# A change to a kernel

A Trainium2 kernel in raw Bass for eight cores. Each change is traced through the code before it is run; then its result is given, and at the end why.

## The inputs

From the reference program:

~~~python
kernel_name = 'mk_hybrid_d1_jaxref_r4_8f8ef9'
~~~

The reference program's inputs, by name, type and shape, before any split over the cores:

~~~text
L0_attn_a_x: float32 [8, 1024, 256]
L0_attn_a_wq: float32 [256, 256]
L0_attn_a_wk: float32 [256, 256]
L0_attn_a_wv: float32 [256, 256]
L0_attn_a_wo: float32 [256, 256]
L0_attn_a_wg1: float32 [256, 128]
L0_attn_a_wg2: float32 [128, 256]
L0_attn_a_norm_w: float32 [256]
L0_attn_b_Wq: float32 [256, 256]
L0_attn_b_bq: float32 [256]
L0_attn_b_Wk: float32 [256, 256]
L0_attn_b_bk: float32 [256]
L0_attn_b_Wv: float32 [256, 256]
L0_attn_b_bv: float32 [256]
L0_attn_b_Wo: float32 [256, 256]
L0_attn_b_bo: float32 [256]
L0_ffn_w_gate: float32 [704, 256]
L0_ffn_w_up: float32 [704, 256]
L0_ffn_w_down: float32 [256, 704]
~~~

## The kernel

This version passes the check below. Parts that the changes do not touch are left out, as marked.

~~~python
import numpy as np
from contextlib import ExitStack
import concourse.bass as bass
from concourse import mybir
F32 = mybir.dt.float32
BF16 = mybir.dt.bfloat16
I32 = mybir.dt.int32
ALU = mybir.AluOpType
ACT = mybir.ActivationFunctionType
AX = mybir.AxisListType
P = 128
D = 256
KD = D // P
# ... lines 14 to 52 left out
        self.scale, self.inv, self.magic, self.out = scale, inv, magic, out
# ... lines 54 to 57 left out
class Quantiser:
    def __init__(self, nc, done, q):
        self.nc, self.done, self.q = nc, done, q
# ... lines 61 to 79 left out
    def divide(self, dve, j):
        q, p = self.q, j % 2
        dve.wait_ge(self.done[q.name + "_inv"], j + 1)
        self.nc.vector.tensor_tensor(blocks(q.data[:, p, :]), blocks(q.data[:, p, :]),
                                     spread(q.inv[:, p, :], q.n), ALU.mult).then_inc(self.done[q.name + "_normed"], 1)
# ... lines 85 to 89 left out
    def roundings(self, dve, j):
        q, p = self.q, j % 2
        dve.wait_ge(self.done[q.name + "_power"], j + 1)
        self.nc.vector.tensor_scalar(q.magic[:, p, :], q.magic[:, p, :], 1.0, ROUND, ALU.max,
                                     ALU.mult).then_inc(self.done[q.name + "_magic"], 1)
    def round_all(self, pool, j):
        q, p = self.q, j % 2
        pool.wait_ge(self.done[q.name + "_magic"], j + 1)
        self.nc.gpsimd.tensor_tensor(q.data[:, p, :], q.data[:, p, :], q.magic[:, p, :],
                                     ALU.add).then_inc(self.done[q.name + "_shifted"], 1)
# ... lines 100 to 102 left out
    def rescale(self, dve, j):
# ... lines 104 to 107 left out
        self.nc.vector.tensor_tensor(blocks(q.out[:, p, :]), blocks(q.data[:, p, :]),
                                     spread(q.scale[:, p, :], q.n), ALU.mult).then_inc(self.done[q.name + "q"], 1)
# ... lines 110 to 113 left out
class Front:
# ... lines 115 to 117 left out
        self.done, self.b = Sems(nc, ctx, tag), buffers
# ... lines 119 to 122 left out
        p, done = j % 2, self.done
# ... lines 124 to 128 left out
    def deviation(self, pool, j):
        p, done, rstd = j % 2, self.done, self.b["rstd"]
        pool.wait_ge(done["moments"], j + 1)
        self.nc.gpsimd.tensor_scalar(rstd[:, p, :], self.b["mv"][:, p, 1:2], EPS, None,
                                     ALU.add).then_inc(done["var_eps"], 1)
# ... lines 134 to 136 left out
    def normalise(self, dve, j):
        p, done = j % 2, self.done
# ... lines 139 to 141 left out
        self.nc.vector.tensor_scalar(self.b["xn"][:, p, :], self.x[:, j, :], self.b["mv"][:, p, 0:1],
                                     self.b["rstd"][:, p, :], ALU.subtract, ALU.mult).then_inc(done["xn"], 1)
# ... lines 144 to 147 left out
def in_slots(slot, first, end, unroll=2):
    for t in range(first, end):
        slot(t, t % unroll)
def ffn_phase(nc, mem, tag, tiles, weights, front, attention=None, stores=(), stored=None):
# ... lines 152 to 156 left out
    with ExitStack() as ctx:
        done = front.done
        def sb(name, shape, dt=F32):
            return ctx.enter_context(nc.sbuf_tensor(f"{tag}_{name}", shape, dt))
        def ps(name, shape, dt=F32):
            return ctx.enter_context(nc.psum_tensor(f"{tag}_{name}", shape, dt))
        def there(j):
            return 0 <= j < tiles
        ident, minus_half = mem["ident"], mem["minus_half"]
# ... lines 166 to 197 left out
        def _(sp):
            if proj:
                sp.wait_ge(attention["filled"], 2 * 16)
            for n, (to, source) in enumerate(stores):
                sp.wait_ge(done["x"], tiles * (n + 1) // len(stores))
# ... lines 203 to 206 left out
        def _(dve):
            V = nc.vector
            def gated(j, p):
# ... lines 210 to 213 left out
                V.tensor_tensor(halves(h[:, p, :]), up_ps[:, :, 0:HALF], halves(silu[:, p, :]),
                                ALU.mult).then_inc(done["h"], 1)
            def add_down(j):
                dve.wait_ge(done["down"], j + 1)
                V.tensor_tensor(x[:, j, :], x[:, j, :], down_ps, ALU.add).then_inc(done["x"], 1)
# ... lines 219 to 225 left out
            def project_normalise(c):
# ... lines 227 to 229 left out
                V.tensor_scalar(proj.xn[:, c % 2, :], x[:, c, :], proj.mv[:, c % 2, 0:1], proj.rstd[:, c % 2, :],
                                ALU.subtract, ALU.mult).then_inc(done["p_xn"], 1)
            def project_cosines(c):
# ... lines 233 to 236 left out
                V.tensor_tensor(out, both, proj.w["cos"][:, c, :].unsqueeze(1).to_broadcast(
                    [P, 2 * HEADS_B, DH]), ALU.mult).then_inc(done["p_cosq"], 1)
            def project_rope_sum(c):
                dve.wait_ge(done["p_sinq"], c + 1)
                V.tensor_tensor(proj.cosq[:, c % 2, :], proj.cosq[:, c % 2, :], proj.sinq[:, :],
                                ALU.add).then_inc(done["p_roped"], 1)
# ... lines 243 to 307 left out
        def _(pool):
            G = nc.gpsimd
            def project_deviation(c):
                pool.wait_ge(done["p_moments"], c + 1)
                G.tensor_scalar(proj.rstd[:, c % 2, :], proj.mv[:, c % 2, 1:2], EPS, None,
                                ALU.add).then_inc(done["p_var_eps"], 1)
# ... lines 314 to 328 left out
            def project_rope_sum(c):
                pool.wait_ge(done["p_cosq"], c + 1)
                pool.wait_ge(done["p_sinq"], c + 1)
                G.tensor_tensor(proj.cosq[:, c % 2, :], proj.cosq[:, c % 2, :], proj.sinq[:, :],
                                ALU.add).then_inc(done["p_roped"], 1)
# ... lines 334 to 361 left out
        def _(act):
            A = nc.scalar.activation
            def project_turned(c):
# ... lines 365 to 367 left out
                A(proj.xnT[:, :, :], proj.bank_turned(c, "x")[:, 0:KD, :], ACT.Copy).then_inc(done["p_xnT"], 1)
            def project_qk_out(c):
# ... lines 370 to 372 left out
                A(proj.qk[:, c % 2, :], proj.bank(c, "qk"), ACT.Copy).then_inc(done["p_qk_out"], 1)
            def project_v_out(c):
                act.wait_ge(done["p_v_mm"], c + 1)
                A(attention["V"][:, c, 0:HEADS_B * VW].rearrange("p (h n) -> p h n", n=VW)[:, :, 0:DH],
                  proj.by_head(proj.bank(c, "v")[:, 0:D]), ACT.Copy).then_inc(done["p_v_out"], 1)
            def copied(ap, a, n):
                first, end, step = PART_SLOTS[a][n]
# ... lines 380 to 392 left out
            def project_rows_out(t, n):
# ... lines 394 to 397 left out
                A(proj.rows_of(c, n), proj.rows_bank(c, n), ACT.Copy).then_inc(done["p_rows_s"], 1)
            def slot(t, p):
                if there(t + 1):
# ... lines 401 to 403 left out
                    A(halves(silu[:, 1 - p, :]), gate_ps[:, :, 0:HALF], ACT.Silu).then_inc(done["silu"], 1)
# ... lines 405 to 407 left out
                if there(t - 1):
# ... lines 409 to 412 left out
                    A(hqT[0:tail, 1 - p, HK - 1, :], hT_ps[0:tail, HK - 1, :],
                      ACT.Copy).then_inc(done["hqT"], 1)
                if there(t + 2):
# ... lines 416 to 418 left out
                    A(xqT[:, p, :, :], xT_ps, ACT.Copy).then_inc(done["xqT"], 1)
# ... lines 420 to 444 left out
        def _(pe):
# ... lines 446 to 451 left out
            def project_turn_rows(t, n):
# ... lines 453 to 456 left out
                before = proj.group_before(c, n)
                if before:
                    pe.wait_ge(done["p_rows_v" if proj.on_vector(*before) else "p_rows_s"], proj.emptied(*before))
                else:
                    pe.wait_ge(done["silu"], tiles)
                a, first = n // 2, n % 2 * HEADS_ROWS
# ... lines 463 to 482 left out
            def project_turn_x(c):
# ... lines 484 to 488 left out
                if proj.alone(c):
                    pe.wait_ge(done["silu"], tiles)
                    pe.wait_ge(done["h"], tiles)
# ... lines 492 to 495 left out
            def slot(t, p):
# ... lines 497 to 534 left out
                if there(t - 1):
                    pe.wait_ge(done["hqT"], t)
                    pe.wait_ge(done["xqT"], min(t + 3, tiles))
# ... lines 538 to 561 left out
BATCH, CHUNKS = 1, 8
CORES = 8
HEADS_A = 2
STATE_SCALE = (2.0 * P) ** -0.5
PI32 = float(np.float32(3.141592653589793))
PI_1 = 201.0 / 64.0
PI_2 = float(np.round((np.pi - PI_1) * 2.0 ** 22) / 2.0 ** 22)
PI_3 = float(np.pi - PI_1 - PI_2)
# ... lines 570 to 575 stand in the diff
PIECES = {slot: (slot + 1,) for slot in range(-1, 6)}
FIRST_TURN_SLOT = CHUNKS - 1
FFN_HK = -(-INNER // P)
WEIGHT_COLS = 2 * FFN_HK * D + KD * INNER
WEIGHT_PIECES = -(-WEIGHT_COLS // WEIGHT_PIECE)
TURN_GROUPS = {FIRST_TURN_SLOT: ([], [0, 1]), FIRST_TURN_SLOT + 1: ([2, 3], [4, 5]),
               FIRST_TURN_SLOT + 2: ([6, 7], [8])}
def weight_groups(held):
# ... lines 584 to 586 left out
    for t, wT in enumerate((wgT, wuT)):
        for r in range(0, FFN_HK, 2):
            blocks = [((t * FFN_HK + r + e) * D + k * P, P, tail if r + e == FFN_HK - 1 else P)
                      for k in range(KD) for e in range(2)]
            if r + 2 < FFN_HK:
                copies = [(P, lambda bank: bank.rearrange("p (k n) -> p k n", k=KD), wT[:, :, r * P:(r + 2) * P])]
            else:
                copies = [(P, lambda bank: bank.rearrange("p (k n) -> p k n", k=KD)[:, :, 0:P + tail],
                           wT[:, :, r * P:INNER])]
            groups.append((blocks, copies))
    first = 2 * FFN_HK * D
# ... lines 598 to 605 left out
def gla_phase(nc, mem, tag, tiles, w, loads, lent, held, attention, front):
    x = mem["x"]
    H2 = HEADS_A * P
    with ExitStack() as ctx:
        done = Sems(nc, ctx, tag)
        def sb(name, shape, dt=F32):
            return ctx.enter_context(nc.sbuf_tensor(f"{tag}_{name}", shape, dt))
        def ps(name, shape, dt=F32):
            return ctx.enter_context(nc.psum_tensor(f"{tag}_{name}", shape, dt))
        def there(j):
            return 0 <= j < tiles
        def hands_on(j):
            return j < tiles - 1
        ident, ident_b, minus_half = mem["ident"], mem["ident_b"], mem["minus_half"]
# ... lines 620 to 628 left out
        kk = sb("kk", [P, DEEP, H2])
        f = sb("f", [P, DEEP, H2])
        v = sb("v", [P, DEEP, H2])
        vb = sb("vb", [P, DEEP, H2], BF16)
# ... lines 633 to 636 left out
        turn = sb("turn", [P, DEEP, HEADS_A, P])
        delta = sb("delta", [P, DEEP, H2])
        qq = sb("qq", [P, DEEP, H2])
        prod = sb("prod", [P, DEEP, 2 * H2])
        qd = sb("qd", [P, DEEP, H2], BF16)
        qs = sb("qs", [P, DEEP, H2], BF16)
        ks = sb("ks", [P, DEEP, H2], BF16)
        att = sb("att", [P, DEEP, HEADS_A, P])
        kT = sb("kT", [P, DEEP, H2])
        ksT = sb("ksT", [P, DEEP, H2], BF16)
        o = sb("o", [P, DEEP, D])
        ostats = sb("ostats", [P, DEEP, 6])
        omv = sb("omv", [P, DEEP, 2])
        orstd = sb("orstd", [P, DEEP, 1])
# ... lines 651 to 656 stand in the diff
        mask = sb("mask", [P, NL, HEADS_A, P // 2], I32)
        eye2 = sb("eye2", [P, HEADS_A, P])
        WB = WEIGHT_COLS // FP4_BLOCK
        ffn_rows, spare = lent[:, 0:WEIGHT_COLS], lent[:, WEIGHT_COLS:]
        w_scale, w_inv = spare[:, 0:WB], spare[:, WB:2 * WB]
        w_magic = spare[:, 2 * WB:2 * WB + 2 * WEIGHT_PIECE].rearrange("p (a n) -> p a n", a=2)
# ... lines 663 to 666 left out
        score_ps = ps("score_ps", [P, 2, 512])
        u_ps = ps("u_ps", [P, 2, HEADS_A, P])
# ... lines 669 to 671 left out
        out_ps = bank0[:, :]
# ... lines 673 to 675 left out
        o_ps = bank6[:, 0, :].rearrange("p (h n) -> p h n", h=HEADS_A)
# ... lines 677 to 680 left out
        diag_ps = score_ps[:, 0, 0:H2].rearrange("p (h n) -> p h n", h=HEADS_A)
        def piece(n):
            first, end = n * WEIGHT_PIECE, min((n + 1) * WEIGHT_PIECE, WEIGHT_COLS)
            return slice(first, end), slice(first // FP4_BLOCK, end // FP4_BLOCK), end - first
        def weight_blocks(n):
            return ffn_rows[:, piece(n)[0]].rearrange("p (b e) -> p b e", e=FP4_BLOCK)
        def over_blocks(ap, n):
            blocks = piece(n)[1]
# ... lines 689 to 694 stand in the diff
            n = H2 >> i
            at = 2 * H2 - 2 * n
            return prod[:, p, at:at + n]
        def product_pairs(p, i):
            return products(p, i).rearrange("p (b a) -> p b a", a=2)
        phase = ctx.enter_context(ExitStack())
        block = phase.enter_context(nc.Block())
        @block.sync
        def _(sp):
            for dst, src, loaded in loads["first"]:
# ... lines 705 to 719 left out
        def _(dve):
# ... lines 721 to 729 left out
            def query(j, p):
                dve.wait_ge(done["sig"], j + 1)
                if j >= DEEP:
                    dve.wait_ge(done["diag"], j - DEEP + 1)
                V.scalar_tensor_tensor(q0[:, p, :], z_ps[:, 0:2, :].rearrange("p a n -> p (a n)"),
                                       STATE_SCALE, sig[:, p, :], ALU.mult,
                                       ALU.mult).then_inc(done["q0"], 1)
            def running_sums(j, p):
                dve.wait_ge(done["sign"], j + 1)
# ... lines 739 to 756 stand in the diff
                name, before = (("delta1", "theta"), ("delta2", "delta1"), ("delta", "delta2"))[n]
                dve.wait_ge(done[before], j + 1)
                V.scalar_tensor_tensor(delta[:, p, :], flat, -(PI_1, PI_2, PI_3)[n], delta[:, p, :],
                                       ALU.mult, ALU.add).then_inc(done[name], 1)
            def query_starts(j, p):
                dve.wait_ge(done["delta"], j + 1)
                V.tensor_tensor(qd[:, p, :], q0[:, p, :], delta[:, p, :], ALU.mult).then_inc(done["qd"], 1)
                dve.wait_ge(done["decay"], j + 1)
                if j >= DEEP:
                    dve.wait_ge(done["o_sum"], j - DEEP + 1)
                V.tensor_tensor(qq[:, p, :], q0[:, p, :], products(p, 0), ALU.mult).then_inc(done["qq0"], 1)
            def query_level(j, p, i):
                if i == 0:
                    dve.wait_ge(done["qq0"], j + 1)
                    V.tensor_tensor(qs[:, p, :], qq[:, p, :], delta[:, p, :],
                                    ALU.mult).then_inc(done["qs0"], 1)
                    return
                L = LEVELS[i - 1]
                dve.wait_ge(done["scores%d" % (i - 1)], j + 1)
                first = product_pairs(p, i - 1)[:, :, 0].unsqueeze(2).to_broadcast([P, H2 // 2 // L, L])
                second, second_s = (halves(ap[:, p, :], L)[:, :, 1, :] for ap in (qq, qs))
                V.tensor_tensor(second, second, first, ALU.mult)
                V.tensor_tensor(second_s, second_s, first, ALU.mult).then_inc(done["qs%d" % i], 1)
            def take_diagonal(j, p):
                dve.wait_ge(done["diag"], j + 1)
                if j == 0:
                    dve.wait_ge(done["eye"], HEADS_A)
                if j >= DEEP:
                    dve.wait_ge(done["o_sum"], j - DEEP + 1)
                V.tensor_tensor(att[:, p, :, :], diag_ps, eye2[:, :, :], ALU.mult).then_inc(done["att_diag"], 1)
            def take_level(j, p, i):
                L = LEVELS[i]
                if j == 0 and i == 0:
                    dve.wait_ge(done["mask"], 16)
                dve.wait_ge(done["scores%d" % i], j + 1)
                dve.wait_ge(done["att_diag" if i == 0 else "att%d" % (i - 1)], j + 1)
                V.copy_predicated(halves(att[:, p, :, :].rearrange("p h n -> p (h n)"), L)[:, :, 1, :],
                                  mask[:, i, :, :].rearrange("p h (b l) -> p (h b) l", l=L),
                                  level_ps(i).rearrange("p h (b l) -> p (h b) l", l=L)
                                  ).then_inc(done["att%d" % i], 1)
            def gate_output(j, p):
                dve.wait_ge(done["o_sum"], j + 1)
                dve.wait_ge(done["gate"], j + 1)
                if j >= DEEP:
                    dve.wait_ge(done["o_turned"], j - DEEP + 1)
                V.tensor_tensor(o[:, p, :], o_ps.rearrange("p a n -> p (a n)"), gate[:, p, :],
                                ALU.mult).then_inc(done["o"], 1)
                dve.wait_ge(done["o"], j + 1)
# ... lines 805 to 821 stand in the diff
                V.tensor_reduce(w_scale[:, piece(n)[1]], weight_blocks(n), AX.X, ALU.max,
                                apply_absolute_value=True).then_inc(done["w_amax"], 1)
            def weights_scales(n):
                dve.wait_ge(done["w_amax"], n + 1)
                b = piece(n)[1]
                V.tensor_scalar(w_scale[:, b], w_scale[:, b], 1.0 / 6.0, 1e-12, ALU.mult,
# ... lines 828 to 832 left out
            def weights_below_ties(n):
                dve.wait_ge(done["w_recip"], n + 1)
                b = piece(n)[1]
                V.tensor_scalar(w_inv[:, b], w_inv[:, b], BELOW_TIE, None, ALU.mult).then_inc(done["w_inv"], 1)
            def weights_divide(n):
                dve.wait_ge(done["w_inv"], n + 1)
                V.tensor_tensor(weight_blocks(n), weight_blocks(n), over_blocks(w_inv, n),
                                ALU.mult).then_inc(done["w_normed"], 1)
# ... lines 841 to 847 left out
            def weights_rescale(n):
                dve.wait_ge(done["w_rounded"], n + 1)
                V.tensor_tensor(weight_blocks(n), weight_blocks(n), over_blocks(w_scale, n),
                                ALU.mult).then_inc(done["w_quantised"], 1)
# ... lines 852 to 860 left out
            def next_front(t, *stages):
                j = t - tiles
# ... lines 863 to 872 left out
            def slot(t, p):
                nxt, p_next = there(t + 1), (p + 1) % DEEP
                now = there(t)
                late, p_late = there(t - 1), (p - 1) % DEEP
                last, p_last = there(t - 2), (p - 2) % DEEP
                next_front(t, "statistics")
                if late:
                    query_level(t - 1, p_late, 4)
                    take_level(t - 1, p_late, 3)
# ... lines 882 to 889 stand in the diff
                if there(t + 2):
                    statistics(t + 2, (p + 2) % DEEP)
                if late:
                    query_level(t - 1, p_late, 5)
                    take_level(t - 1, p_late, 4)
                if t > tiles:
                    gate_output(t - 2, p_last)
# ... lines 897 to 901 left out
                if now:
                    query_level(t, p, 1)
                    take_level(t, p, 0)
                weights(t, 4)
                if last and t <= tiles:
                    gate_output(t - 2, p_last)
# ... lines 908 to 917 stand in the diff
                if now:
                    query_level(t, p, 2)
                    take_level(t, p, 1)
                if nxt:
# ... lines 922 to 928 stand in the diff
                if nxt:
                    deltas(t + 1, p_next, 1)
                    deltas(t + 1, p_next, 2)
                if now:
                    query_level(t, p, 3)
                    take_level(t, p, 2)
                weights(t, "rescale")
                if nxt:
                    query_starts(t + 1, p_next)
                    query_level(t + 1, p_next, 0)
            dve.wait_ge(loads["ident"], 16)
# ... lines 940 to 946 stand in the diff
            front.x_rows.rescale(dve, front.READY - 1)
        @block.gpsimd
        def _(pool):
            G = nc.gpsimd
            def constants():
                for kept in loads["pads"]:
                    G.memset(kept, 0.0).then_inc(done["zeroed"], 1)
                G.memset(minus_half[:], -0.5).then_inc(done["made"], 1)
                G.memset(ones[:], 1.0).then_inc(done["made"], 1)
                G.memset(minus_one[:], -1.0).then_inc(done["made"], 1)
                G.memset(mem["ones_row"][:], 1.0).then_inc(done["made"], 1)
                G.memset(turns[:], 0.0).then_inc(done["made"], 1)
                G.memset(state[:], 0.0).then_inc(done["made"], 1)
                G.memset(state_s[:], 0.0).then_inc(done["made"], 1)
                pool.wait_ge(loads["ident"], 16)
                G.tensor_copy(ident_b[:], ident[:]).then_inc(done["made"], 1)
            def key_products(j, p, i):
                pool.wait_ge(done["decay" if i == 1 else "prod%d" % (i - 1)], j + 1)
                pairs = product_pairs(p, i - 1)
                G.tensor_tensor(products(p, i), pairs[:, :, 0], pairs[:, :, 1],
                                ALU.mult).then_inc(done["prod%d" % i], 1)
            def key_starts(j, p):
                pool.wait_ge(done["delta"], j + 1)
                pool.wait_ge(done["kk"], j + 1)
                if j >= DEEP:
                    pool.wait_ge(done["k_turned"], j - DEEP + 1)
                G.tensor_tensor(ks[:, p, :], kk[:, p, :], delta[:, p, :], ALU.mult).then_inc(done["ks0"], 1)
            def key_level(j, p, i):
                L = LEVELS[i - 1]
                pool.wait_ge(done["scores%d" % (i - 1)], j + 1)
                second = product_pairs(p, i - 1)[:, :, 1].unsqueeze(2).to_broadcast([P, H2 // 2 // L, L])
                first, first_s = (halves(ap[:, p, :], L)[:, :, 0, :] for ap in (kk, ks))
                G.tensor_tensor(first, first, second, ALU.mult)
                G.tensor_tensor(first_s, first_s, second, ALU.mult).then_inc(done["ks%d" % i], 1)
            def minus_root(j, p, name, spread, out, shift, moments):
                pool.wait_ge(done[moments], j + 1)
                G.tensor_scalar(out[:, p, :], spread[:, p, 1:2], EPS, None,
                                ALU.add).then_inc(done["%s_eps" % name], 1)
# ... lines 985 to 990 left out
                G.tensor_scalar(shift[:, p, :], spread[:, p, 0:1], out[:, p, :], -1.0, ALU.mult,
                                ALU.mult).then_inc(done[name], 1)
# ... lines 993 to 996 left out
            def weights_shift(n):
                pool.wait_ge(done["w_magic"], n + 1)
                c, magic = piece(n)[0], w_magic[:, n % 2, 0:piece(n)[2]]
                G.tensor_tensor(ffn_rows[:, c], ffn_rows[:, c], magic, ALU.add).then_inc(done["w_shifted"], 1)
# ... lines 1001 to 1009 left out
            def slot(t, p):
                nxt, p_next = there(t + 1), (p + 1) % DEEP
                now = there(t)
                late, p_late = there(t - 1), (p - 1) % DEEP
                last, p_last = there(t - 2), (p - 2) % DEEP
# ... lines 1015 to 1055 left out
        def _(act):
            A = nc.scalar.activation
            def keys_out(j, p):
                act.wait_ge(done["k_turned"], j + 1)
                if j >= DEEP:
                    act.wait_ge(done["state_sums"], j - DEEP + 1)
                A(kT[:, p, :], kT_ps, ACT.Copy)
                A(ksT[:, p, :], ksT_ps, ACT.Copy).then_inc(done["kT"], 1)
            def normalise(j, p):
# ... lines 1065 to 1067 left out
                A(xn[:, p, :], x[:, j, :], ACT.Identity, bias=shift[:, p, :],
                  scale=rstd[:, p, :]).then_inc(done["xn"], 1)
            def normalise_output(j, p):
                act.wait_ge(done["orstd"], j + 1)
                A(o[:, p, :], o[:, p, :], ACT.Identity, bias=oshift[:, p, :],
                  scale=orstd[:, p, :]).then_inc(done["on"], 1)
            def weights_roundings(n):
# ... lines 1075 to 1078 left out
                A(magic, magic, ACT.Relu, bias=minus_one[:, :]).then_inc(done["w_over"], 1)
                act.wait_ge(done["w_over"], n + 1)
                A(magic, magic, ACT.Copy, bias=ROUND, scale=ROUND).then_inc(done["w_magic"], 1)
            def normed_out(j, p):
# ... lines 1083 to 1085 left out
                A(xnT[:, p, :, :], xT_ps, ACT.Copy).then_inc(done["xnT"], 1)
            def gates(j, p):
                act.wait_ge(done["z"], j + 1)
                if j >= DEEP:
                    act.wait_ge(done["k_turned"], j - DEEP + 1)
                    act.wait_ge(done["ks%d" % NL], j - DEEP + 1)
                A(kk[:, p, :], z_ps[:, 2:4, :].rearrange("p a n -> p (a n)"),
                  ACT.Sigmoid).then_inc(done["kk"], 1)
# ... lines 1094 to 1097 left out
                act.wait_ge(done["kk"], j + 1)
                if j >= DEEP:
                    act.wait_ge(done["decay"], j - DEEP + 1)
                A(f[:, p, :], kk[:, p, :], ACT.Copy, bias=1.0, scale=-1.0).then_inc(done["f"], 1)
# ... lines 1102 to 1104 left out
                if j >= 2:
                    act.wait_ge(done["turn"], j - 1)
                A(sign[:, j % 2, :], f[:, p, :], ACT.Sign, bias=minus_half[:, :]).then_inc(done["sign"], 1)
                act.wait_ge(done["sign"], j + 1)
                A(flip[:, p, :], sign[:, j % 2, :], ACT.Square).then_inc(done["turns_sign"], 1)
                act.wait_ge(done["turns_sign"], j + 1)
                A(flip[:, p, :], flip[:, p, :], ACT.Copy, bias=1.0, scale=-2.0).then_inc(done["flip"], 1)
            def values_out(j, p):
                act.wait_ge(done["vg"], j + 1)
                if j >= DEEP:
                    act.wait_ge(done["state_sums"], j - DEEP + 1)
                    act.wait_ge(done["g2"], j - DEEP + 1)
                A(g1[:, p, :], g1_ps, ACT.Copy).then_inc(done["g1"], 1)
                A(v[:, p, :], v_ps, ACT.Copy).then_inc(done["v"], 1)
                act.wait_ge(done["v"], j + 1)
                A(vb[:, p, :], v[:, p, :], ACT.Copy).then_inc(done["vb"], 1)
            def output_gate(j, p):
# ... lines 1122 to 1124 left out
                A(gate[:, p, :], g2_ps, ACT.Sigmoid).then_inc(done["gate"], 1)
            def angles(j, p):
                act.wait_ge(done["turn"], j + 1)
                if j >= DEEP:
                    act.wait_ge(done["ks%d" % NL], j - DEEP + 1)
                    act.wait_ge(done["qs%d" % NL], j - DEEP + 1)
                A(delta[:, p, :], turn[:, p, :, :].rearrange("p a n -> p (a n)"), ACT.Copy,
                  scale=PI32).then_inc(done["theta"], 1)
            def output_out(j, p):
                act.wait_ge(done["o_turned"], j + 1)
                if j == 0:
                    act.wait_ge(loads["gla"]["out"], 2 * 16)
                if j >= DEEP:
                    act.wait_ge(done["out"], j - DEEP + 1)
# ... lines 1139 to 1144 stand in the diff
                    last = A(target, form(turn_banks[n % 2]), ACT.Copy)
                last.then_inc(done["w_moved"], 1)
            def slot(t, p):
                nxt, p_next = there(t + 1), (p + 1) % DEEP
                now = there(t)
# ... lines 1150 to 1161 stand in the diff
                    values_out(t + 1, p_next)
                if there(t + 2):
# ... lines 1164 to 1175 stand in the diff
                    for n in before:
                        weights_out(n)
# ... lines 1178 to 1183 stand in the diff
            def turn_x(j, p):
                pe.wait_ge(done["xn"], j + 1)
                if j == 0:
                    pe.wait_ge(loads["ident"], 16)
                if j >= 5:
                    pe.wait_ge(done["x"], j - 4)
                for k in range(KD):
                    last = nc.tensor.transpose(xT_ps[:, k, :], xn[:, p, k * P:(k + 1) * P], ident[:, :])
                last.then_inc(done["x_turned"], 1)
            def diagonal(j, p):
                pe.wait_ge(done["qd"], j + 1)
                pe.wait_ge(done["ks0"], j + 1)
                pe.wait_ge(done["kk"], j + 1)
                if j >= 1:
                    pe.wait_ge(done["att%d" % (LATE - 1)], j)
                for hd in range(HEADS_A):
                    s = slice(hd * P, (hd + 1) * P)
                    mm(diag_ps[:, hd, :], kk[:, p, s], q0[:, p, s], start=True, stop=False)
                    last = mm(diag_ps[:, hd, :], ks[:, p, s], qd[:, p, s], start=False, stop=True)
                last.then_inc(done["diag"], 1)
            def scores(j, p, i):
                L = LEVELS[i]
                if i == LATE:
                    if j >= 1:
                        pe.wait_ge(done["att%d" % (NL - 1)], j)
                else:
# ... lines 1210 to 1215 stand in the diff
                    mm(out, kk[:, p, s], halves(qq[:, p, s], L)[:, :, 1, :], start=True, stop=False)
                    last = mm(out, ks[:, p, s], halves(qs[:, p, s], L)[:, :, 1, :], start=False, stop=True)
                last.then_inc(done["scores%d" % i], 1)
            def turn_keys(j, p):
                pe.wait_ge(done["ks%d" % NL], j + 1)
                if j == 0:
                    pe.wait_ge(done["made"], MADE)
                if j >= 1:
                    pe.wait_ge(done["kT"], j)
                for hd in range(HEADS_A):
                    s = slice(hd * P, (hd + 1) * P)
                    nc.tensor.transpose(kT_ps[:, s], kk[:, p, s], ident[:, :])
                    last = nc.tensor.transpose(ksT_ps[:, s], ks[:, p, s], ident_b[:, :])
                last.then_inc(done["k_turned"], 1)
            def outputs(j, p):
                pe.wait_ge(done["qs%d" % NL], j + 1)
                pe.wait_ge(done["att%d" % (NL - 1)], j + 1)
                pe.wait_ge(done["v"], j + 1)
                if j >= 1:
                    pe.wait_ge(done["oT"], j)
                    pe.wait_ge(done["state"], j)
                for hd in range(HEADS_A):
                    s = slice(hd * P, (hd + 1) * P)
                    mm(o_ps[:, hd, :], att[:, p, hd, :], v[:, p, s], start=True, stop=False)
                    mm(o_ps[:, hd, :], qq[:, p, s], state[:, j % BATCH, hd, :], start=False, stop=False)
                    last = mm(o_ps[:, hd, :], qs[:, p, s], state_s[:, j % BATCH, hd, :], start=False,
                              stop=True)
                last.then_inc(done["o_sum"], 1)
# ... lines 1244 to 1253 stand in the diff
                    pe.wait_ge(loads["gla"]["qk"], 2 * 16)
                pe.wait_ge(done["xnT"], j + 1)
                if j >= 1:
                    pe.wait_ge(done["q0"], j)
                for n in range(4):
                    for k in range(KD):
                        last = mm(z_ps[:, n, :], w["qk"][:, n // 2, k, (n % 2) * P:(n % 2 + 1) * P],
                                  xnT[:, p, k, :], start=k == 0, stop=k == KD - 1)
                last.then_inc(done["z"], 1)
            def project_v(j, p):
# ... lines 1264 to 1267 left out
                for k in range(KD):
                    mm(v_ps, xnT[:, p, k, :], w["v"][:, k, :], start=k == 0, stop=k == KD - 1)
                for k in range(KD):
                    last = mm(g1_ps, w["g1"][:, k, :], xnT[:, p, k, :], start=k == 0, stop=k == KD - 1)
                last.then_inc(done["vg"], 1)
            def project_gate(j, p):
                pe.wait_ge(done["v"], j + 1)
                mm(g2_ps, g1[:, p, :], w["g2"][:, :], start=True, stop=True).then_inc(done["g2"], 1)
            def turn_output(j, p):
                pe.wait_ge(done["on"], j + 1)
                for k in range(KD):
                    last = nc.tensor.transpose(oT_ps[:, k, :], o[:, p, k * P:(k + 1) * P], ident[:, :])
                last.then_inc(done["o_turned"], 1)
            def project_output(j, p):
# ... lines 1282 to 1289 stand in the diff
                    pe.wait_ge(done["q0"], tiles)
                if n == 1:
                    pe.wait_ge(done["gate"], tiles)
                if n >= 2:
                    pe.wait_ge(done["w_moved"], n - 1)
                for at, (first, cols, kept) in enumerate(groups[n][0]):
                    last = nc.tensor.transpose(turn_banks[n % 2][0:cols, at * P:at * P + kept],
                                               ffn_rows[0:kept, first:first + cols], ident[0:kept, 0:kept])
                last.then_inc(done["w_turned"], 1)
            def slot(t, p):
                nxt, p_next = there(t + 1), (p + 1) % DEEP
                now = there(t)
                late, p_late = there(t - 1), (p - 1) % DEEP
                last, p_last = there(t - 2), (p - 2) % DEEP
                before, after = TURN_GROUPS.get(t, ([], []))
                if now:
                    diagonal(t, p)
                if late:
                    scores(t - 1, p_late, 4)
                if now:
                    scores(t, p, 0)
                if last:
                    outputs(t - 2, p_last)
                if late:
# ... lines 1314 to 1321 stand in the diff
                    project_v(t + 1, p_next)
                if late:
                    scores(t - 1, p_late, 6)
                if there(t + 2):
                    turn_x(t + 2, (p + 2) % DEEP)
                if nxt:
# ... lines 1328 to 1333 stand in the diff
                    turn_output(t - 2, p_last)
                if late and hands_on(t - 1):
                    turn_keys(t - 1, p_late)
                if last:
                    project_output(t - 2, p_last)
                if now:
                    scores(t, p, 3)
                for n in after:
                    turn_weights(n)
            in_slots(slot, -2, tiles + 2, DEEP)
# ... lines 1344 to 1346 left out
TILES_B = 8
SEQ = TILES_B * P
HALF_TILES = TILES_B // 2
SLOTS = 6
ROWS = SLOTS * DH
PART_SLOTS = (((0, 6, 2), (1, 4, 2), (5, 6, 1)), ((3, 6, 1), (1, 3, 1), (0, 1, 1)))
SHARED_SLOTS = (4, 1)
HEADS_ROWS = 8
ROW_GROUPS = 2 * HEADS_B // HEADS_ROWS
SCALE_B = DH ** -0.5
GROUP = 4
GROUPS = HEADS_B // GROUP
QHALF = 512
VW = DH + 1
# ... lines 1361 to 1364 left out
PHASES = [(qh, g) for qh in range(2) for g in range(GROUPS)]
# ... lines 1366 to 1374 left out
EARLY_UNITS = UNITS_END[0] + 3 * len(phase_units(1)) // 4
# ... lines 1376 to 1382 left out
def step_cost(m):
    ph, kt = STEPS[m]
    first = max(0, kt * P - PHASES[ph][0] * QHALF)
    return STEP_WEIGHT * GROUP * (2 * (QHALF - first) + P * (kt * P >= PHASES[ph][0] * QHALF))
def schedule():
    u, first, ends = EARLY_UNITS, [], [0]
# ... lines 1389 to 1423 left out
MISC_USES = misc_uses()
def misc_before(use, n):
    at = [u[0:2] for u in MISC_USES].index((use, n))
    return MISC_USES[at - 1][2:] if at else None
class Projection:
    def __init__(self, sb, ps, done, attention):
        self.w, self.done = attention["w"], done
# ... lines 1431 to 1446 left out
    def bank(self, c, use):
# ... lines 1448 to 1458 left out
    def copies(self, c, a, n):
        first, end, step = PART_SLOTS[a][n]
# ... lines 1461 to 1479 left out
    def rows_of(self, c, n):
        a, first = n // 2, n % 2 * HEADS_ROWS
        heads = slice(first, first + HEADS_ROWS)
        if a == 0:
            at = c % HALF_TILES * P
            return self.rows[0][0:ROWS, c // HALF_TILES, heads, at:at + P]
        return self.rows[1][0:ROWS, heads, c * P:(c + 1) * P]
def attention_phase(nc, mem, tag, attention, front):
    x = mem["x"]
    w, QT, KT, V = (attention[n] for n in ("w", "QT", "KT", "V"))
    with ExitStack() as ctx:
        done = Sems(nc, ctx, tag)
        def sb(name, shape, dt=F32):
            return ctx.enter_context(nc.sbuf_tensor(f"{tag}_{name}", shape, dt))
        def ps(name, shape, dt=F32):
            return ctx.enter_context(nc.psum_tensor(f"{tag}_{name}", shape, dt))
        ident, ident_b = mem["ident"], mem["ident_b"]
# ... lines 1497 to 1504 left out
        att = sb("att", [P, TILES_B, D])
# ... lines 1506 to 1528 left out
        def _(dve):
# ... lines 1530 to 1550 left out
            def divide_half(ph):
# ... lines 1552 to 1556 left out
                VE.tensor_tensor(
# ... lines 1558 to 1560 left out
                    ALU.mult).then_inc(done["att"], 1)
            def add_output(c):
                dve.wait_ge(done["out"], c + 1)
                VE.tensor_tensor(x[:, c, :], x[:, c, :], out_bank(c), ALU.add).then_inc(done["x_sum"], 1)
# ... lines 1565 to 1592 left out
        def _(pool):
            for c in range(TILES_B):
# ... lines 1595 to 1600 left out
                nc.gpsimd.tensor_tensor(x[:, c, :], x[:, c, :], w["bo"][:, :], ALU.add).then_inc(done["x"], 1)
        @block.scalar
        def _(act):
            A = nc.scalar.activation
            def take_half(ph):
# ... lines 1606 to 1608 left out
                A(OT[:, :], OT_ps[:, :], ACT.Copy).then_inc(done["OT"], 1)
            def rows_out(ph):
# ... lines 1611 to 1613 left out
                A(max_rows[:, :], misc_max, ACT.Copy).then_inc(done["max_rows"], 1)
            def turned_out(c):
# ... lines 1616 to 1618 left out
                A(attT[:, c % 2, :, :], turn_bank(c)[:, 0:D].rearrange("p (k t) -> p k t", t=P),
                  ACT.Copy).then_inc(done["attT"], 1)
            rows_out(0)
            for m, (ph, s) in enumerate(STEPS):
                cs = first_query(m)
                for hh in range(GROUP):
                    if hh == 2 and s == 0 and ph > 0:
                        take_half(ph - 1)
                    act.wait_ge(done["scores"], GROUP * m + hh + 1)
                    if m >= 2:
                        act.wait_ge(done["weighted"], m - 1)
                    A(PT[:, m % 2, hh, cs:QHALF], ST[:, (GROUP * m + hh) % SCORE_RING, cs:QHALF],
                      ACT.Exp, scale=SCALE_B).then_inc(done["exp"], 1)
# ... lines 1632 to 1639 left out
        def _(pe):
            mm = nc.tensor.matmul
            def max_unit(u):
                ph, i, hh, half = UNITS[u]
                keys, masked = unit_keys(i, half)
                at, k_first = i % HALF_TILES * P, half * QHALF
# ... lines 1646 to 1654 left out
            def wait_misc(use, n):
                before = misc_before(use, n)
                if before:
                    pe.wait_ge(done[before[0]], before[1])
# ... lines 1659 to 1663 left out
            def scores(m, hh):
                ph, kt = STEPS[m]
                qh, g = PHASES[ph]
                cs = first_query(m)
                if kt == 0 and hh == 0:
                    pe.wait_ge(done["max_in"], 16 * (ph + 1))
                n = GROUP * m + hh
                if n >= SCORE_RING:
                    pe.wait_ge(done["exp"], n - SCORE_RING + 1)
                h = g * GROUP + hh
                diag = kt * P >= qh * QHALF
                last = mm(ST[:, n % SCORE_RING, cs:QHALF], KT[:, h, kt * P:(kt + 1) * P],
                          QT[:, qh, h, cs:QHALF], start=True, stop=not diag)
                if diag:
                    last = mm(ST[:, n % SCORE_RING, cs:cs + P], ident_b[:, :], w["mask_k"][:, :],
                              start=False, stop=True)
                last.then_inc(done["scores"], 1)
            def weigh(m):
# ... lines 1682 to 1687 left out
                for hh in range(GROUP):
                    at = (g * GROUP + hh) * VW
# ... lines 1690 to 1698 left out
            def turn_output(c):
                pe.wait_ge(done["att"], GROUPS * (c // HALF_TILES + 1))
                if c < HALF_TILES:
                    wait_misc("turn", c)
# ... lines 1703 to 1761 left out
def hybrid_block(nc, x_in, out, a, b, f, consts):
    HK = -(-INNER // P)
    tail = INNER - (HK - 1) * P
    with ExitStack() as ctx:
        def sb(name, shape, dt=F32):
            return ctx.enter_context(nc.sbuf_tensor(name, shape, dt))
# ... lines 1768 to 1790 left out
                     "V": sb("att_V", [P, TILES_B, (HEADS_B - 1) * VW + VCOLS]),
# ... lines 1792 to 1799 left out
        with ExitStack() as first_half:
# ... lines 1801 to 1814 left out
            first = [(mem["ident"][:], consts["ident"], ident_loaded), (x[:, 0:2, :], by_tile[:, 0:2, :], x_loaded[0])]
# ... lines 1816 to 1845 left out
    after = np.triu(np.ones((P, P), np.float32), 1) * MASKED
# ... lines 1847 to 1889 left out
~~~

## The check

Each version is built for the chip and then run in the instruction-level simulator with its race detector on. The run must end, and the outputs must be finite and agree with the reference within bounds. A version can fail by a data race, a semaphore race, a deadlock, NaN or inf, wrong values, a read of memory that it has not written, or a refusal by the build. The simulator fills memory that was never written with NaN and refuses most reads of bytes that still belong to an earlier tile. The race detector takes semaphore waits and drains, with what follows from them, as order. Queue order serves between TensorE's matmuls and transposes, except in the row-tile case below; on another engine it does not order a compute instruction's write after an earlier compute instruction's read, whatever the distance. It also counts as data races, when nothing orders them, two engines on one PSUM bank and 32-partition quadrant, reads included; two matmuls from different row tiles of one tiling mode into one bank and quadrant; and two Pool instructions in which different Q7 cores both read or both write the same 16 partitions, the cores being counted from each operand's start partition. A wait on an engine's compute instruction covers its earlier compute instructions. Most reads of SBUF or PSUM bytes last written under another tensor's name are refused, padding included.

## Change 1, to the kernel above

~~~diff
--- before.py
+++ after.py
@@ -570,6 +570,7 @@
 LEVELS = [1, 2, 4, 8, 16, 32, 64]
 NL = len(LEVELS)
 LATE = 4
+DIRECT = (5, 6)
 MADE = 8
 DEEP = 3
 WEIGHT_PIECE = 640
@@ -651,6 +652,7 @@
         oT = sb("oT", [P, DEEP, KD, P])
         state = sb("state", [P, BATCH, HEADS_A, P])
         state_s = sb("state_s", [P, BATCH, HEADS_A, P], BF16)
+        faded = sb("faded", [P, 2, HEADS_A, P])
         turns = sb("turns", [P, BATCH, HEADS_A])
         ones = sb("ones", [P, P])
         minus_one = sb("minus_one", [P, 1])
@@ -689,6 +691,11 @@
             return ap[:, blocks].unsqueeze(2).to_broadcast([P, blocks.stop - blocks.start, FP4_BLOCK])
         def level_ps(i):
             return score_ps[:, int(i >= LATE), 0:H2 // 2].rearrange("p (h n) -> p h n", h=HEADS_A)
+        def direct_blocks(i):
+            L = LEVELS[i]
+            at = (LEVELS[i] - LEVELS[DIRECT[0]]) * HEADS_A
+            bank = score_ps[:, 1, at:at + HEADS_A * L].rearrange("p (h n) -> p h n", h=HEADS_A)
+            return [(first, bank[first:first + L, :, :]) for first in range(0, P, 2 * L)]
         def halves(ap, L):
             return ap.rearrange("p (b a l) -> p b a l", a=2, l=L)
         def products(p, i):
@@ -739,18 +746,18 @@
                 if j == 0:
                     dve.wait_ge(done["made"], MADE)
                 if j >= 1:
-                    dve.wait_ge(done["turns"], j)
+                    dve.wait_ge(done["turn"], j)
                 for hd in range(HEADS_A):
+                    before = turn[:, (p - 1) % DEEP, hd, P - 1:P] if j >= 1 else turns[:, j % BATCH, hd:hd + 1]
                     last = V.tensor_tensor_scan(turn[:, p, hd, :], sign[:, j % 2, hd * P:(hd + 1) * P],
-                                                ones[:, :], turns[:, j % BATCH, hd:hd + 1], ALU.add,
-                                                ALU.mult)
+                                                ones[:, :], before, ALU.add, ALU.mult)
                 last.then_inc(done["turn"], 1)
             def decays(j, p):
-                dve.wait_ge(done["turn"], j + 1)
-                V.tensor_copy(turns[:, j % BATCH, :], turn[:, p, :, P - 1]).then_inc(done["turns"], 1)
                 dve.wait_ge(done["flip"], j + 1)
                 if j >= DEEP:
-                    dve.wait_ge(done["state"], j - DEEP + 1)
+                    dve.wait_ge(done["k_turned"], j - DEEP + 1)
+                if j > DEEP:
+                    dve.wait_ge(done["faded"], j - DEEP)
                 V.tensor_tensor(products(p, 0), flip[:, p, :], f[:, p, :], ALU.mult).then_inc(done["decay"], 1)
             def deltas(j, p, n):
                 flat = turn[:, p, :, :].rearrange("p a n -> p (a n)")
@@ -805,17 +812,6 @@
                 V.bn_stats(ostats[:, p, :], o[:, p, :]).then_inc(done["ostats"], 1)
                 dve.wait_ge(done["ostats"], j + 1)
                 V.bn_aggr(omv[:, p, :], ostats[:, p, :]).then_inc(done["omoments"], 1)
-            def next_state(j, p):
-                dve.wait_ge(done["state_sums"], j + 1)
-                for s, kept in ((0, state), (1, state_s)):
-                    for hd in range(HEADS_A):
-                        last = V.scalar_tensor_tensor(
-                            kept[:, j % BATCH, hd, :], kept[:, j % BATCH, hd, :],
-                            products(p, NL)[:, hd:hd + 1], u_ps[:, s, hd, :], ALU.mult, ALU.add)
-                last.then_inc(done["state"], 1)
-            def add_output(j):
-                dve.wait_ge(done["out"], j + 1)
-                V.tensor_tensor(x[:, j, :], x[:, j, :], out_ps, ALU.add).then_inc(done["x"], 1)
             def weights_largest(n):
                 if n in loads["rows"]:
                     dve.wait_ge(*loads["rows"][n])
@@ -882,8 +878,6 @@
                 if nxt:
                     query(t + 1, p_next)
                 weights(t, 0)
-                if there(t - 3):
-                    add_output(t - 3)
                 if now:
                     take_diagonal(t, p)
                 weights(t, 1)
@@ -908,10 +902,7 @@
                 next_front(t, 2, 3)
                 if late:
                     query_level(t - 1, p_late, 6)
-                    take_level(t - 1, p_late, 5)
                 weights(t, 5)
-                if last and hands_on(t - 2):
-                    next_state(t - 2, p_last)
                 next_front(t, 4, 5)
                 if nxt:
                     decays(t + 1, p_next)
@@ -922,7 +913,6 @@
                     deltas(t + 1, p_next, 0)
                 if late:
                     query_level(t - 1, p_late, 7)
-                    take_level(t - 1, p_late, 6)
                 next_front(t, 6)
                 if t > tiles:
                     front.x_rows.rescale(dve, t - tiles - 1)
@@ -940,7 +930,6 @@
             for hd in range(HEADS_A):
                 V.tensor_copy(eye2[:, hd, :], ident[:, :]).then_inc(done["eye"], 1)
             in_slots(slot, -2, tiles + 2, DEEP)
-            add_output(tiles - 1)
             dve.wait_ge(loads["masks"], 2 * 16)
             for n, name in enumerate(("mask_q", "mask_k")):
                 V.tensor_copy(attention["w"][name][:], loads["score_masks"][:, n, :])
@@ -1139,6 +1128,28 @@
                 for k in range(KD):
                     last = A(oT[:, p, k, :], oT_ps[:, k, :], ACT.Copy, scale=w["norm"][:, k:k + 1])
                 last.then_inc(done["oT"], 1)
+            def output_added(j):
+                act.wait_ge(done["out"], j + 1)
+                A(x[:, j, :], out_ps, ACT.Copy).then_inc(done["x"], 1)
+            def fade_state(j, p):
+                act.wait_ge(done["prod%d" % NL], j + 1)
+                act.wait_ge(done["state"], j)
+                for s, kept in ((0, state), (1, state_s)):
+                    for hd in range(HEADS_A):
+                        last = A(faded[:, s, hd, :], kept[:, 0, hd, :], ACT.Copy,
+                                 scale=products(p, NL)[:, hd:hd + 1])
+                last.then_inc(done["faded"], 1)
+            def next_state(j):
+                act.wait_ge(done["state_sums"], j + 1)
+                act.wait_ge(done["o_sum"], j + 1)
+                A(state[:, 0, :, :], u_ps[:, 0, :, :], ACT.Copy)
+                A(state_s[:, 0, :, :], u_ps[:, 1, :, :], ACT.Copy).then_inc(done["state"], 1)
+            def take_direct(j, p, i):
+                L = LEVELS[i]
+                act.wait_ge(done["scores%d" % i], j + 1)
+                for first, bank in direct_blocks(i):
+                    last = A(att[first:first + L, p, :, first + L:first + 2 * L], bank, ACT.Copy)
+                last.then_inc(done["att%d" % i], 1)
             def weights_out(n):
                 act.wait_ge(done["w_turned"], n + 1)
                 for rows, form, target in groups[n][1]:
@@ -1150,12 +1161,16 @@
                 late, p_late = there(t - 1), (p - 1) % DEEP
                 last, p_last = there(t - 2), (p - 2) % DEEP
                 before, after = TURN_GROUPS.get(t, ([], []))
+                if there(t - 3):
+                    output_added(t - 3)
                 if t == FIRST_TURN_SLOT + 2:
                     for n in before:
                         weights_out(n)
                 if nxt:
                     gates(t + 1, p_next)
                     angles(t + 1, p_next)
+                if late:
+                    take_direct(t - 1, p_late, 5)
                 if there(t + 2):
                     normalise(t + 2, (p + 2) % DEEP)
                 if nxt:
@@ -1164,12 +1179,18 @@
                     normed_out(t + 2, (p + 2) % DEEP)
                 if nxt:
                     output_gate(t + 1, p_next)
+                if late:
+                    take_direct(t - 1, p_late, 6)
                 if last:
                     normalise_output(t - 2, p_last)
+                if last and hands_on(t - 2):
+                    next_state(t - 2)
                 for n in PIECES.get(t, ()):
                     weights_roundings(n)
                 if last:
                     output_out(t - 2, p_last)
+                if late and t - 1 >= 1 and hands_on(t - 1):
+                    fade_state(t - 1, p_late)
                 if late and hands_on(t - 1):
                     keys_out(t - 1, p_late)
                 if t != FIRST_TURN_SLOT + 2:
@@ -1178,6 +1199,7 @@
                 for n in after:
                     weights_out(n)
             in_slots(slot, -2, tiles + 2, DEEP)
+            output_added(tiles - 1)
         @block.tensor
         def _(pe):
             mm = nc.tensor.matmul
@@ -1210,6 +1232,15 @@
                     pe.wait_ge(done["att_diag" if i == 0 else "att%d" % (i - 1)], j + 1)
                 pe.wait_ge(done["qs%d" % i], j + 1)
                 pe.wait_ge(done["ks%d" % i], j + 1)
+                if i in DIRECT:
+                    for first, bank in direct_blocks(i):
+                        for hd in range(HEADS_A):
+                            k = slice(hd * P + first, hd * P + first + L)
+                            q = slice(k.stop, k.stop + L)
+                            mm(bank[:, hd, :], kk[:, p, k], qq[:, p, q], start=True, stop=False)
+                            last = mm(bank[:, hd, :], ks[:, p, k], qs[:, p, q], start=False, stop=True)
+                    last.then_inc(done["scores%d" % i], 1)
+                    return
                 for hd in range(HEADS_A):
                     s = slice(hd * P, (hd + 1) * P)
                     out = level_ps(i)[:, hd, :].rearrange("p (b l) -> p b l", l=L)
@@ -1244,10 +1275,16 @@
             def state_sums(j, p):
                 pe.wait_ge(done["kT"], j + 1)
                 pe.wait_ge(done["vb"], j + 1)
+                if j >= 1:
+                    pe.wait_ge(done["faded"], j)
                 for hd in range(HEADS_A):
                     s = slice(hd * P, (hd + 1) * P)
-                    mm(u_ps[:, 0, hd, :], kT[:, p, s], v[:, p, s], start=True, stop=True)
-                    last = mm(u_ps[:, 1, hd, :], ksT[:, p, s], vb[:, p, s], start=True, stop=True)
+                    mm(u_ps[:, 0, hd, :], kT[:, p, s], v[:, p, s], start=True, stop=j == 0)
+                    if j > 0:
+                        mm(u_ps[:, 0, hd, :], ident[:, :], faded[:, 0, hd, :], start=False, stop=True)
+                    last = mm(u_ps[:, 1, hd, :], ksT[:, p, s], vb[:, p, s], start=True, stop=j == 0)
+                    if j > 0:
+                        last = mm(u_ps[:, 1, hd, :], ident[:, :], faded[:, 1, hd, :], start=False, stop=True)
                 last.then_inc(done["state_sums"], 1)
             def project_qk(j, p):
                 if j == 0:
@@ -1282,8 +1319,8 @@
                 pe.wait_ge(done["oT"], j + 1)
                 pe.wait_ge(done["xnT"], min(j + 5, tiles))
                 for k in range(KD):
-                    last = mm(out_ps, oT[:, p, k, :], w["o"][:, k, :], start=k == 0, stop=k == KD - 1)
-                last.then_inc(done["out"], 1)
+                    mm(out_ps, oT[:, p, k, :], w["o"][:, k, :], start=k == 0, stop=False)
+                mm(out_ps, ident[:, :], x[:, j, :], start=False, stop=True).then_inc(done["out"], 1)
             def turn_weights(n):
                 if n == 0:
                     pe.wait_ge(done["w_quantised"], WEIGHT_PIECES)
@@ -1314,8 +1351,6 @@
                     scores(t - 1, p_late, 5)
                 for n in before:
                     turn_weights(n)
-                if last and hands_on(t - 2):
-                    state_sums(t - 2, p_last)
                 if now:
                     scores(t, p, 1)
                 if nxt:
@@ -1328,6 +1363,8 @@
                     project_gate(t + 1, p_next)
                 if now:
                     scores(t, p, 2)
+                if last and hands_on(t - 2):
+                    state_sums(t - 2, p_last)
                 if there(t + 2):
                     project_qk(t + 2, (p + 2) % DEEP)
                 if last:
~~~

### Trace

1. Hunks in order.
- `DIRECT = (5, 6)` is added.
- `faded` [P,2,2,128] F32 is added, 2048 bytes per partition.
- `direct_blocks` slices score_ps bank 1.
- `running_sums` seeds from the previous `turn` slot. `decays` drops the `turns` copy and swaps its `state` wait for `k_turned` and `faded`.
- DVE loses `next_state`, `add_output` and `take_level` 5 and 6.
- ACT gains `output_added`, `fade_state`, `next_state` and `take_direct`.
- PE gains block scores for levels 5 and 6, identity matmuls into u_ps and out_ps, and a later `state_sums`.

2. `direct_blocks` geometry. For i=5, L=32 and at=0, so columns 0:64 are used, with blocks first=0 and 64. For i=6, L=64 and at=(64-32)*2=64, so columns 64:192, with first=0 only. Output partitions are 0:32, 64:96 and 0:64, starting at legal column-tile positions. lhsT is `kk[:, p, k]` [128,L] and rhs [128,L], giving out [L,L]. For hd=1, first=64, i=5, k is 192:224 and q is 224:256, the second half of that block. K is 128 throughout, so there is one row tile.

3. Do the `start=True` matmuls harm open groups? The Trainium skill's PSUM page states that `first_mm` clears bits over the bank and the written quadrants, not data. Each hd group is closed by its ks/qs matmul before the next start, so nothing half-summed is hit.

4. Bank 1 of score_ps: PE against readers. Level 4 is read by DVE, and `scores` 5 waits `att4` at j+1. `scores` 6 waits `att5`, which ACT increments after its last block copy. The next tile's level 4 waits `att6` (`done["att%d" % (NL - 1)]`). No two engines meet there.

5. `take_direct` writes att[0:32, 32:64], att[64:96, 96:128], then att[0:64, 64:128]: key rows and query columns of the same pairs the mask selected. It follows `att4` through scores5. `outputs` waits `att6`, covering both ACT writes. `take_diagonal` for j>=3 waits `o_sum`, which is after them. Shapes [L,2,L] agree on both sides.

6. `running_sums`. At j=1 the seed is turn[:,0,hd,127:128] after a wait on `turn` >= 1. Slot p is rewritten at j=3; the scan that read slot 0 as a seed was j=1, and the wait `turn` >= 3 covers it. ACT `angles(0)` read that slot before producing sign(3), which DVE waits for. In the printed code `deltas` writes delta, not `turn`, so the carried value is intact. At j=0 `turns` comes from the memset behind `made`.

7. `decays`. Which readers of prod must finish? products(p,0) is columns 0:256. Pool readers finish before `ks7`, hence before `k_turned`. DVE readers `qq0` and level 1 are followed by DVE waits on `scores` of later levels. products(p,7) is now read by ACT only for tiles 1 to 6. For j=4, `faded` >= 1 means tile 1, which is exactly slot 4-3. For j=3, tile 0 is never faded, so no wait is owed. Pool's later products wait `decay`, and hence all of this.

8. The state, first trips. state_sums(0) gives u alone; since state was zeroed, dropping the faded term is exact. next_state(0) copies u and increments `state` to 1. fade_state(1) waits `state` >= 1 and `prod7` >= 2, then `faded` is 1. state_sums(1) waits `faded` >= 1. Last: fade(6) gives `faded` 6, and state_sums(6) waits 6.

9. u_ps is 2*2*128*4 = 2048 bytes, one bank. Each of its four groups closes before the next begins. state_sums(j+1) waits `faded` j+1, whose fade waited `state` j+1, so the ACT reads of u_ps are complete. The rewrite of `faded` follows `state_sums` through `state`. next_state waits `o_sum` j+1, so PE has finished reading the old state. Its ACT predecessor's read is ordered through `faded`, then PE.

10. out_ps and x. The last matmul adds ident times x[:, j]; PE already follows the load through statistics, ACT normalise and `xn`. `output_added` waits `out`, so the overwrite of x follows that read. Does project_output(4) overwrite out_ps before output_added(3) reads it? It waits `oT` >= 5, whose increment comes from ACT slot 6, and that slot begins with output_added(3); a wait on an ACT instruction covers earlier ones. turn_x(5) waits `x` >= 1, which output_added(0) at ACT slot 3 supplies. Slots 3 to 9 handle tiles 0 to 6, and the tail call handles 7.

11. Lost DVE cover. `outputs` used to inherit DVE order from `att6` and `state`. o_ps read by gate_output(j-1) in slot j+1 precedes `qs7`(j) on DVE, and `outputs` waits `qs7`; `oT` >= j also covers it. `next_front` works on tiles 0 and 1 in slots 8 and 9, long after ACT wrote them. Its own waits are not printed.

12. Deadlock, middle slot t=4. ACT: output_added(1) needs PE slot 3. gates(5) and angles(5) need z and turn. take_direct(3,5) needs scores(3,5), placed early in PE slot 4; outputs(2) ahead of it needs `att6`(2), `oT` 2 and `state` 2, all from ACT slot 3. scores(3,6) needs `att5`, already given before ACT reaches normed_out(6), which needs turn_x(6) after scores 6. take_direct 6 then finds its scores issued. next_state(2) needs state_sums(2), which waits `faded` >= 2 from ACT slot 3 and follows scores(4,2), fed by DVE and Pool. fade(3) needs `state` >= 3, just given. No cycle appears.

13. Tail. In slots 8 and 9 turn_weights waits `w_moved` from earlier weights_out calls. In slot 9 output_added(6) precedes weights_out and needs only PE slot 8. That closes.

14. Legality. An ACT Copy with a [P,1] scale already serves oT. ACT reads PSUM and writes SBUF, bf16 for state_s included. The PE operand `faded` is in SBUF. The SBUF total cannot be formed; growth is 2 KiB. Are unseen waits on `turns` possible? None is printed.

15. Numerics. The sum plus x, and u plus faded, keep the fp32 additions; state_s is rounded to bf16 once, as before.

16. Weighing. No printed line yields a fault. The riskiest access is the overwrite of out_ps by project_output while ACT reads it, closed by `pe.wait_ge(done["oT"], j + 1)`. What remains is unseen space and unseen waits. The forecast is a pass.

Verdict before the run: it passes the check (chance of passing: 77 in 100).

### Result

The version deadlocked.

~~~text
DeadlockException: Deadlock detected!
simulate(): machine quiescent with 15 timeline(s) still parked — deadlock:
  Core 0: ACT waits for PE, PE waits for ACT.
  Core 0: ACT is stuck at I-1411 (EventSemaphore, just before kernel.py:1106): gla_state_sums (Sem226) is 0 and must be >= 1. PE I-2030 (Matmult, kernel.py:1285) would add 1, but comes 10 instructions after I-2017, where PE is stuck; 6 more instructions would add to it.
  Core 0: PE is stuck at I-2017 (Matmult, kernel.py:1312): gla_v (Sem219) is 3 and must be >= 4. ACT I-1413 (Activation, kernel.py:1107) would add 1, but comes 2 instructions after I-1411, where ACT is stuck; 4 more instructions would add to it.
  Core 0: SP is stuck at I-83 (DMACopy, kernel.py:722): gla_w
~~~

## Trying a fix

On core 0, ACT waits for `state_sums` >= 1 and PE for `v` >= 4; the SP line is cut. ACT's wait is in `values_out(3)`, slot 2: with `DEEP` = 3 it needs tile 0's sums before the copy that brings `v` to 4. PE's wait is in `project_gate(3)`, also slot 2. The change moved `state_sums(t - 2, p_last)` behind `project_gate(t + 1, p_next)` and `scores(t, p, 2)`, so each engine holds the increment that the other needs. A repair can issue the sums before the gate projection while keeping the wait that protects `v`, `vb` and `g1`. Directly before `project_gate` keeps them later than originally; `project_v`, `scores` 6 and `turn_x` need no result of that `values_out`. The other printed ring wait, `keys_out(t - 1)`, asks for tile t-4 and is met.

~~~diff
--- before.py
+++ after.py
@@ -1360,10 +1360,10 @@
                 if there(t + 2):
                     turn_x(t + 2, (p + 2) % DEEP)
+                if last and hands_on(t - 2):
+                    state_sums(t - 2, p_last)
                 if nxt:
                     project_gate(t + 1, p_next)
                 if now:
                     scores(t, p, 2)
-                if last and hands_on(t - 2):
-                    state_sums(t - 2, p_last)
                 if there(t + 2):
                     project_qk(t + 2, (p + 2) % DEEP)
~~~

In slot t the sums need `kT`, `vb` and `faded` of tile t-2 or earlier, all issued by ACT by slot t-1, so they can run while ACT stands in `values_out(t + 1)`. That frees the copy, then `project_gate`. `u_ps` stays guarded through `faded` and `state`. The new order adds no printed cycle. The remaining risk is a race or a left-out wait that the early deadlock hid, chiefly around the work moved from DVE to ACT; a pass is still more likely. Chance of passing: 80 in 100.

The patched version passed the check.

The pass confirms that issuing the sums before `project_gate` breaks the cycle, in simulation only, as the patched version was not run on a chip. The patch cures the fault and adds no wait. It gives up only the placing of the sums behind `project_gate` and `scores` 2. The first lines of `project_v`, where its waits would stand, are left out, so the try's remark about it rests partly on unseen lines. The message bears it out for slot 2: PE had passed `project_v(3)` and stood in `project_gate(3)` while ACT was still held in `values_out(3)`.

## Why change 1 failed

The deciding rule shows in the message, which places each missing increment after the instruction where its engine is stuck: each engine meets its waits in program order, and a wait holds what follows it. The same pair of waits stood in the earlier passing kernel, where PE issued `state_sums` before `project_v` and so before `project_gate`.

A chip would hang too (not run): the Trainium skill's tensor-engine page keeps MATMULs in program order, and its hang guide lists unsatisfiable semaphore waits as a cause of hangs.

The trace in hindsight. Step 12 went wrong. It walked slot 4 and wrote that "next_state(2) needs state_sums(2), which waits `faded` >= 2 from ACT slot 3 and follows scores(4,2), fed by DVE and Pool". It thereby assumed that nothing on PE between scores(4,1) and `state_sums(2)` depended on ACT work held up by that same call.

It skipped `project_gate(5)`, which stands in between and waits `v` >= 6. On the ACT side it skipped `values_out(5)`, which waits `state_sums` >= 3, the count of `state_sums(2)`. The pattern was complete in the very slot chosen, though the run meets it first in slot 2.

Both waits, the call `values_out(t + 1, p_next)` and the new place of `state_sums` are printed. Step 1 recorded "a later `state_sums`", but no step listed the waiters on that semaphore. "No cycle appears" was false, and step 16's finding fell with it.

To carry over. When a producing call is moved later in an engine's queue, list every wait on its semaphore. For each item the call now follows, check whether that item waits, directly or through another engine, on something the waiting engine issues only after its own wait.
